# A change to a kernel

A Trainium2 kernel in raw Bass. Each change is traced through the code before it is run; then its result is given, and at the end why.

## The inputs

From the reference program:

~~~python
kernel_name = 'mk_gnn_preln_d2_gnn_r8_4a5d30'
~~~

The reference program's inputs, by name, type and shape:

~~~text
x: float32 [6250, 256]
src: int32 [106250]
dst: int32 [106250]
edge_attr_4: float32 [106250, 4]
edge_attr_8: float32 [106250, 8]
node_vec1: float32 [6250, 1]
L0_gnn_W_sc0: float32 [64, 64]
L0_gnn_W_sc1: float32 [64, 64]
L0_gnn_W_lin1_0: float32 [64, 64]
L0_gnn_W_lin1_1: float32 [64, 64]
L0_gnn_fc_w0: float32 [8, 64]
L0_gnn_fc_w1: float32 [64, 256]
L0_gnn_W_lin2_0: float32 [128, 64]
L0_gnn_W_lin2_1: float32 [128, 64]
L1_gnn_W0: float32 [256, 256]
L1_gnn_al0: float32 [4, 64]
L1_gnn_ar0: float32 [4, 64]
L1_gnn_b0: float32 [256]
L1_gnn_W1: float32 [256, 256]
L1_gnn_al1: float32 [4, 64]
L1_gnn_ar1: float32 [4, 64]
L1_gnn_b1: float32 [256]
~~~

## The kernel

This version passes the check below. Parts that the changes do not touch are left out, as marked.

~~~python
from contextlib import ExitStack
import concourse.bass as bass
from concourse import mybir
F32 = mybir.dt.float32
I32 = mybir.dt.int32
ACT = mybir.ActivationFunctionType
ALU = mybir.AluOpType
AX = mybir.AxisListType
P = 128
N = 6250
E = 106250
D = 256
MUL = 64
HEADS = 4
HF = D // HEADS
NBAS = 8
RN = 64
G = 8
GE = G * P
NG = -(-E // GE)
NTILES = NG * G
EP = NG * GE
NW = 128
PB = 2 * P
NPB = 2 * -(-(N + NW) // (2 * PB))
NC = NPB * PB
NT = NC // P
SPARE = NC - NW
QV = 2
# ... lines 30 to 36 stand in the diff
EPS = 1e-5
INV_M = MUL ** -0.5
C_S = 0.3826834261417389
# ... lines 40 to 42 left out
NEG_SLOPE = 0.2
class Mem:
    pass
def allocate(nc, ctx, io):
    m = Mem()
    m.io = io
    m.sems = ctx
    def sb(name, shape, dt=F32):
        return ctx.enter_context(nc.sbuf_tensor(name, shape, dt))
    def dram(name, shape, dt=F32):
        return nc.dram_tensor(name, shape, dt, kind="Internal").ap()
    m.h_rows = dram("h_rows", (NC, D))
    m.x_skip = dram("x_skip", (NC, D))
    m.x1_rows = dram("x1_rows", (NC, D))
    m.hT = [dram(f"hT{l}", (NPB, P, 2 * PB)) for l in range(2)]
# ... lines 58 to 64 stand in the diff
    m.scratch = sb("scratch", [P, SCRATCH])
    m.src = sb("src_sb", [P, NTILES], I32)
    m.dst = sb("dst_sb", [P, NTILES], I32)
# ... lines 68 to 72 left out
    m.ident = sb("ident", [P, P])
# ... lines 74 to 76 left out
    m.lin1 = sb("lin1_sb", [P, 2, 4 * MUL])
    m.lin2 = sb("lin2_sb", [P, 4, P])
    m.wz = [sb(f"wz{l}", [P, 2, ZW]) for l in range(2)]
# ... lines 80 to 86 stand in the diff
def table_base(m, v):
    return m.tab[0:1, bass.ds(v + (VT + 1), 1)]
def load_group(eng, m, v):
# ... lines 90 to 94 left out
def setup_stage(nc, m):
    io = m.io
    with ExitStack() as ctx:
        def sb(name, shape, dt=F32):
            return ctx.enter_context(nc.sbuf_tensor(name, shape, dt))
        def sem(name):
            return m.sems.enter_context(nc.semaphore(name))
        free = [0]
        def part(parts, width, dt=F32):
            a = m.scratch[0:parts, free[0]:free[0] + width]
            free[0] += width
            return a if dt == F32 else a.bitcast(dt)
        ends = part(1, 2 * NG, I32)
# ... lines 108 to 114 left out
        ones_lhs = part(1, VP)
        vcol = part(VP, QV)
        gcols = part(VP, NG)
# ... lines 118 to 126 stand in the diff
        s_ends = sem("su_ends")
        s_edges = sem("su_edges")
        s_dstrows = sem("su_dstrows")
# ... lines 130 to 136 left out
        s_flags = sem("su_flags_stored")
        loads = [0]
        block = ctx.enter_context(nc.Block())
# ... lines 140 to 147 stand in the diff
            sp.wait_ge(s_zero, 1)
            todo = [(m.nvec[:, 0:NT], io["nvec_t"]),
                    (m.fc0[0:NBAS, 0:RN], io["fc_w0"]), (m.fc0[NBAS:2 * NBAS, RN:2 * RN], io["fc_w0"]),
                    (m.fc1[0:RN, :], io["fc_w1"]), (m.fc1[RN:2 * RN, :], io["fc_w1"])]
            for c in range(2):
                for half in range(2):
                    rows = slice(half * MUL, half * MUL + MUL)
                    at = half * MUL
# ... lines 156 to 164 left out
            for l in range(2):
                todo.append((m.wz[l][:, :, 0:D], io[f"W{l}"].rearrange("(c p) n -> p c n", p=P)))
                todo.append((m.bias[l][:, :], io[f"b{l}_t"]))
                todo.append((att[:, (2 * l) * D:(2 * l + 1) * D], io[f"al{l}"].partition_broadcast(P)))
                todo.append((att[:, (2 * l + 1) * D:(2 * l + 2) * D], io[f"ar{l}"].partition_broadcast(P)))
            for dst, src in todo:
# ... lines 171 to 177 stand in the diff
                for k in range(2):
                    sp.dma_start(m.steps_i[k:k + 1, at].rearrange("o v -> v o"),
                                 step_i[:, 2 * q + k:2 * q + k + 1]).then_inc(s_tab, 16)
                sp.dma_start(m.steps_f[0:1, at].rearrange("o v -> v o"),
                             step[:, 6 * q + 5:6 * q + 6]).then_inc(s_tab, 16)
            sp.wait_ge(s_tab, 3 * QV * 16)
            sp.dma_start(m.tab[:, 0:VT], m.steps_i[0:1, :]).then_inc(s_tabback, 16)
# ... lines 185 to 195 stand in the diff
                                    pattern=[[-1, P]], channel_multiplier=1)
# ... lines 197 to 202 stand in the diff
                           allow_small_or_imprecise_dtypes=True).then_inc(s_pool, 1)
        @block.tensor
        def _(pe):
            pe.wait_ge(s_dve, ROWS_DONE)
# ... lines 207 to 209 left out
        def _(dve):
            count = [0]
            def done(ins):
                count[0] += 1
                ins.then_inc(s_dve, 1)
                dve.wait_ge(s_dve, count[0])
            V = nc.vector
            V.memset(m.fc0[:], 0.0)
# ... lines 218 to 224 stand in the diff
            dve.wait_ge(s_ends, 16)
            done(V.tensor_tensor(span, ends[:, NG:2 * NG], ends[:, 0:NG], ALU.subtract))
            done(V.tensor_scalar(span7, span, NW.bit_length() - 1, None, ALU.arith_shift_right))
# ... lines 228 to 231 left out
                                        ALU.mult, ALU.add))
            marks["rows"] = count[0]
            done(V.tensor_copy(total, incl[:, NG - 1:NG]))
            done(V.tensor_scalar(total, total, 3.0, None, ALU.add))
            V.tensor_scalar(m.nsteps[:, 0:1], total, 2, None, ALU.arith_shift_right)
            dve.wait_ge(s_pool, 2)
            dve.wait_ge(s_bc, 1)
            for q in range(QV):
                h = hit[:, q * NG:(q + 1) * NG]
                c = step[:, 6 * q:6 * q + 6]
                done(V.tensor_scalar(h, ps_rows[:, 0:NG], vcol[:, q:q + 1], None, ALU.is_le))
                done(V.tensor_reduce(c[:, 0:1], h, AX.X, ALU.add))
# ... lines 244 to 246 left out
                done(V.scalar_tensor_tensor(c[:, 3:4], vcol[:, q:q + 1], float(NW), c[:, 2:3], ALU.mult, ALU.add))
                done(V.tensor_scalar(c[:, 5:6], c[:, 3:4], float(SPARE), None, ALU.min))
                V.tensor_copy(step_i[:, 2 * q:2 * q + 1], c[:, 1:2])
# ... lines 250 to 257 stand in the diff
            V.tensor_scalar(m.nvec[:, NT:2 * NT], m.nvec[:, 0:NT], INV_M, None, ALU.mult)
            V.tensor_scalar(m.nvec[:, 2 * NT:3 * NT], m.nvec[:, 0:NT], C_S * INV_M, None, ALU.mult)
            done(V.tensor_scalar(m.lin2[:], m.lin2[:], OUT_SCALE, None, ALU.mult))
            V.tensor_scalar(m.lin2[0:MUL, 2, 0:MUL], m.lin2[0:MUL, 2, 0:MUL], INV_SQRT3, None, ALU.mult)
            for l in range(2):
                for k in range(2):
                    a = att[:, (2 * l + k) * D:(2 * l + k + 1) * D].rearrange("p (o d) -> p o d", o=1)
                    w = att_w.rearrange("p (c d) -> p c d", c=2)
                    done(V.tensor_tensor(w, m.wz[l][:, :, 0:D], a.broadcast_to([P, 2, D]), ALU.mult))
                    done(V.tensor_reduce(m.wz[l][:, :, D + k * HEADS:D + (k + 1) * HEADS],
                                         att_w.rearrange("p (c h f) -> p c h f", c=2, h=HEADS), AX.X, ALU.add))
        assert loads[0] == SETUP_LOADS, loads
ROWS_DONE = 7
TABLE_DONE = ROWS_DONE + 2 + QV * 8
FLAGS_DONE = TABLE_DONE + 2
SETUP_LOADS = 5 + 8 + 4 + 4 + 8
QUADS = (NPB - 3) // 4 - 1
def in_order(eng, *parts):
    def one_pass(t, r):
        for lag, part in parts:
# ... lines 278 to 302 left out
    def part(width, slots=2):
        a = [m.scratch[:, free[0] + u * width:free[0] + (u + 1) * width] for u in range(slots)]
        free[0] += slots * width
        assert free[0] <= SCRATCH
        return a
# ... lines 308 to 316 left out
    b.den = [a[0:HEADS, :] for a in part(PB, 4)]
# ... lines 318 to 326 left out
        ins = V.bn_stats(b.stat[u][:, 6 * t:6 * t + 6], x[:, t, :])
# ... lines 328 to 330 left out
        ins = V.bn_aggr(b.mv[u][:, 2 * t:2 * t + 2], b.stat[u][:, 6 * t:6 * t + 6])
# ... lines 332 to 336 left out
def scale_and_shift(V, dve, b, u, n, s_sd, s_rs, s_nm):
# ... lines 338 to 341 left out
    V.scalar_tensor_tensor(b.nm[u], mean, -1.0, b.rs[u], ALU.mult, ALU.mult).then_inc(s_nm, 1)
def input_stage(nc, m):
    V = nc.vector
    with ExitStack() as ctx:
        def sem(name):
            return m.sems.enter_context(nc.semaphore("in_" + name))
        def ps(name, cols):
            return ctx.enter_context(nc.psum_tensor("in_" + name, [P, cols], F32))
# ... lines 350 to 360 left out
        def _(sp):
            def load(n, r):
                wait_slot(sp, s_h, n)
                sp.dma_start(tile(b.x[r]), rows_of(m.io["x"], n)).then_inc(x_in[r], 16)
            def load_skip(n, r):
                sp.wait_ge(st_skip[r], slot_loaded(n, r))
                sp.dma_start(tile(b.skip[r]), rows_of(m.io["x"], n)).then_inc(skip_in[r], 16)
# ... lines 368 to 384 left out
        def _(dve):
# ... lines 386 to 390 left out
            def skip(n, r):
# ... lines 392 to 395 left out
                for t in range(2):
# ... lines 397 to 399 left out
                    ins = V.scalar_tensor_tensor(
# ... lines 401 to 406 left out
        def _(act):
# ... lines 408 to 424 left out
            def rows(n, r):
# ... lines 426 to 428 left out
                for t in range(2):
                    zs = m.nvec[:, bass.ds(n * 2 + (NT + t), 1)]
# ... lines 431 to 455 left out
def conv_edge_stage(nc, m):
    V = nc.vector
    with ExitStack() as ctx:
# ... lines 459 to 461 left out
        def part(width, parts=P, slots=2):
            a = [m.scratch[0:parts, free[0] + u * width:free[0] + (u + 1) * width] for u in range(slots)]
            free[0] += slots * width
            assert free[0] <= SCRATCH
            return a
# ... lines 467 to 481 left out
        ps_sum = [ctx.enter_context(nc.psum_tensor(f"ce_sum{u}", [P, 4, NW], F32)) for u in range(2)]
        ea8_in = sem("ea8_in")
        got = [sem(f"gathered{u}") for u in range(2)]
        sp_done, sh_ready, idx_ready, pool_go, hid_ps, hid_ready, w_ready, rel_ready = [
            sem(n) for n in ("sp_done", "sh_ready", "idx_ready", "pool_go", "hid_ps", "hid_ready", "w_ready", "rel_ready")]
# ... lines 487 to 492 left out
        scaled = sem("scaled")
        pair_summed = sem("pair_summed")
        added = sem("added")
# ... lines 496 to 501 left out
        def _(sp):
# ... lines 503 to 505 left out
            quads = load_steps(sp, m)
# ... lines 507 to 513 left out
        def _(act):
            quads = load_steps(act, m)
# ... lines 516 to 524 left out
            def scale(v, j, g):
                act.wait_ge(msg_ready, v * 4 + (j + 1))
                for t in range(2):
                    out = blocks_of(msg[j])[:, t, :, :].rearrange("p b f -> p (b f)")
                    nc.scalar.activation(out[:, 0:4 * MUL], out[:, 0:4 * MUL], ACT.Copy, scale=harmonic(g, 2 * j + t, 0))
                    for c in range(3):
                        ins = nc.scalar.activation(out[:, (5 + c) * MUL:(6 + c) * MUL], out[:, 8 * MUL:9 * MUL], ACT.Copy,
                                                   scale=harmonic(g, 2 * j + t, 1 + c))
# ... lines 533 to 549 left out
        def _(pool):
            quads = load_steps(pool, m)
# ... lines 552 to 559 left out
        def _(pe):
            quads = load_steps(pe, m)
# ... lines 562 to 573 left out
            def sums(v, u, j):
# ... lines 575 to 580 left out
                for t in range(2):
                    at = 2 * (j % 2) + t
                    for c in range(4):
                        blocks = blocks_of(msg[j])[:, t, 2 * c:2 * c + 2, :].rearrange("p b f -> p (b f)")
                        ins = nc.tensor.matmul(ps_sum[u][:, c, :], blocks, hot[j // 2][:, at * NW:(at + 1) * NW],
                                               start=(j == 0 and t == 0 and c == 0), stop=(j == 3 and t == 1),
                                               skip_group_check=True)
# ... lines 588 to 604 left out
        def _(dve):
            quads = load_steps(dve, m)
            def products(v, u, j):
                tiles = xg[u].rearrange("p (k b f) -> p k b f", k=G, b=4)[:, 2 * j:2 * j + 2, :, :]
# ... lines 609 to 632 left out
            def relative(v, u):
                g = load_group(dve, m, v)
                V.tensor_scalar(rel[:, u, :], m.dst[:, bass.ds(g * G, G)], m.base_col[:, bass.ds(v, 1)], None,
                                ALU.subtract).then_inc(rel_ready, 1)
            def one_hots(v, u, half):
                if half == 0:
                    dve.wait_ge(rel_ready, v + 1)
                V.tensor_tensor(hot[half].rearrange("p (k n) -> p k n", k=4),
                                m.cols[:, :].rearrange("p (o n) -> p o n", o=1).broadcast_to([P, 4, NW]),
                                rel[:, u, 4 * half:4 * half + 4].rearrange("p (k o) -> p k o", o=1).broadcast_to([P, 4, NW]),
                                ALU.is_equal).then_inc(hot_ready, 1)
            def add_window(v, u):
                base = load_base(dve, m, v)
# ... lines 646 to 668 left out
def conv_node_stage(nc, m):
    V = nc.vector
    with ExitStack() as ctx:
        def sem(name):
            return m.sems.enter_context(nc.semaphore("cn_" + name))
        def ps(name, cols):
            return ctx.enter_context(nc.psum_tensor("cn_" + name, [P, cols], F32))
# ... lines 676 to 680 left out
        y_in, s_parts, s_zero, pool_go, s_pX, s_x1, s_go, s_bn, s_mv, s_sd, s_rs, s_nm, s_h, s_pT, s_hT, s_pZ, s_rows = [
# ... lines 682 to 744 left out
        def _(dve):
            def fixed(n, r):
                wait_slot(dve, s_pX, n, 2)
                V.tensor_copy(chunks(b.y[r % 2], 4), cols[:, :, bass.ds(n * PB, PB)]).then_inc(y_in, 1)
            def state(n, r):
# ... lines 750 to 755 left out
                for t in range(2):
# ... lines 757 to 759 left out
                    ins = V.scalar_tensor_tensor(
# ... lines 761 to 803 left out
        ins = nc.scalar.copy(b.rows[u][:, t * ZW:(t + 1) * ZW], pZ[u][t][:, :])
# ... lines 805 to 812 left out
def er_in_parts(nc, pool, b, n, u, s_rows, s_parts, st_parts, go):
    er = b.rows[u].rearrange("p (t w) -> p t w", t=2)[:, :, D + HEADS:ZW]
# ... lines 815 to 818 left out
    done = n * 5
    nc.gpsimd.tensor_copy(parts[:, :, 0, :], er).then_inc(s_parts, 1)
    for a in (1, 2):
        pool.wait_ge(s_parts, done + (2 * a - 1)).then_inc(go, 1)
        nc.gpsimd.tensor_tensor(rest, er if a == 1 else rest, parts[:, :, a - 1, :], ALU.subtract).then_inc(s_parts, 1)
        pool.wait_ge(s_parts, done + 2 * a).then_inc(go, 1)
        nc.gpsimd.tensor_copy(parts[:, :, a, :], rest).then_inc(s_parts, 1)
def gat_edge_stage(nc, m, layer):
    V = nc.vector
    BF = mybir.dt.bfloat16
    PARTS = 3
    ACT_TILES = 3
    SPLIT = 2
    with ExitStack() as ctx:
        def sem(name):
            return m.sems.enter_context(nc.semaphore(f"ge{layer}_" + name))
        def sb(name, shape, dt=F32):
            return ctx.enter_context(nc.sbuf_tensor(f"ge{layer}_" + name, shape, dt))
        def ps(name, shape):
            return ctx.enter_context(nc.psum_tensor(f"ge{layer}_" + name, shape, F32))
        free, free_scratch = [3 * NC], [0]
        def part(width, parts=P):
            a = m.nodes[0:parts, free[0]:free[0] + width]
            free[0] += width
            assert free[0] <= 5 * NC
            return a
        def scratch(width, parts=P):
            a = m.scratch[0:parts, free_scratch[0]:free_scratch[0] + width]
            free_scratch[0] += width
            assert free_scratch[0] <= SCRATCH
            return a
        zg = [part(G * ZW) for r in range(4)]
# ... lines 851 to 886 stand in the diff
            def load_er(v, u):
                base = load_base(sp, m, v)
# ... lines 889 to 896 stand in the diff
            with sp.Fori(0, quads) as quad:
                for r in range(4):
# ... lines 899 to 909 stand in the diff
            def stage_idx(v, r):
                g = load_group(act, m, v)
                nc.scalar.copy(idx[:, r, :], m.src[:, bass.ds(g * G, G)]).then_inc(idx_ready, 1)
            def copy_selT(v):
                act.wait_ge(selT_ps, v + 1)
                for k in range(2):
                    at = slice(k * GE // 2, (k + 1) * GE // 2)
                    nc.scalar.copy(selT[:, at], ps_selT[:, at]).then_inc(selT_ready, 1)
# ... lines 918 to 921 left out
            with act.Fori(0, quads) as quad:
                for r in range(4):
                    v = quad * 4 + r
                    u = r % 2
                    act.wait_ge(diff_ready, v + 1)
                    nc.scalar.activation(ex[u][:, :], diff[u][:, :], ACT.Exp).then_inc(ex_ready, 1)
                    nc.scalar.activation(fac[u][:, :], fd[u][:, :], ACT.Exp).then_inc(ex_ready, 1)
                    act.wait_ge(ex_ready, v * 2 + 2)
                    for k in range(G - ACT_TILES, G):
# ... lines 931 to 942 stand in the diff
            def gather(r):
                for k in range(G):
                    nc.gpsimd.indirect_dma_start(
                        zg[r][:, k * ZW:(k + 1) * ZW], None, m.z_rows[layer],
                        bass.IndirectOffsetOnAxis(ap=idx[:, r, k:k + 1], axis=0)).then_inc(got[r], 16)
            with pool.Fori(0, quads) as quad:
# ... lines 949 to 956 stand in the diff
            def transpose_sel(v, r):
                pe.wait_ge(sel_ready, v + 1)
                for k in range(G):
                    ins = nc.tensor.transpose(ps_selT[:, k * P:(k + 1) * P], sel[r][:, k * P:(k + 1) * P], m.ident[:])
                ins.then_inc(selT_ps, 1)
            def spread_er(v, u, er_loads):
                pe.wait_ge(er_in[u], er_loads)
                W = PARTS * HEADS
                for k in range(G):
                    if k % (G // 2) == 0:
                        pe.wait_ge(selT_ready, v * 2 + (k // (G // 2) + 1))
                    ins = nc.tensor.matmul(ps_er[:, k * W:(k + 1) * W], selT[:, k * P:(k + 1) * P], erw[:, u, :],
                                           start=(k == 0), stop=(k == G - 1), skip_group_check=True)
# ... lines 970 to 1014 stand in the diff
            cols = m.nodes[:, 0:2 * NC].rearrange("p (c n) -> p c n", c=2)
            den = m.nodes[0:HEADS, 2 * NC:3 * NC]
            def relative(v, u):
                g = load_group(dve, m, v)
                V.tensor_scalar(rel[:, u, :], m.dst[:, bass.ds(g * G, G)], m.base_col[:, bass.ds(v, 1)], None,
                                ALU.subtract).then_inc(rel_ready, 1)
            def one_hots(v, r):
                dve.wait_ge(rel_ready, v + 1)
                V.tensor_tensor(sel[r].rearrange("p (k n) -> p k n", k=G),
                                m.cols[:, :].rearrange("p (o n) -> p o n", o=1).broadcast_to([P, G, NW]),
                                rel[:, r % 2, :].rearrange("p (k o) -> p k o", o=1).broadcast_to([P, G, NW]),
# ... lines 1026 to 1032 stand in the diff
                rows = zg[r].rearrange("p (k w) -> p k w", k=G)
# ... lines 1034 to 1047 stand in the diff
                window = cols[:, :, bass.ds(base, NW)]
# ... lines 1049 to 1092 stand in the diff
            add_window(last, 1, base)
def gat_node_stage(nc, m, layer):
    V = nc.vector
    with ExitStack() as ctx:
        def sem(name):
            return m.sems.enter_context(nc.semaphore(f"gn{layer}_" + name))
        def ps(name, cols):
            return ctx.enter_context(nc.psum_tensor(f"gn{layer}_" + name, [P, cols], F32))
# ... lines 1101 to 1104 left out
        x_in, den_in, skip_in = [[sem(f"{n}_in{r}") for r in range(4)] for n in ("x", "den", "skip")]
        den_moved, s_max, s_den, s_pR, s_t, s_v, s_neg, s_ex, s_em, s_hT, s_pT, s_pZ, s_rows, s_parts, s_zero, pool_go = [
            sem(n) for n in ("den_moved", "max", "den", "pR", "t", "v", "neg", "ex", "em", "hT", "pT", "pZ", "rows", "parts", "zeroed", "pool_go")]
# ... lines 1108 to 1111 left out
        def _(sp):
            def load_den(n, r):
                wait_slot(sp, s_pR, n)
                sp.dma_start(b.den[r], m.den_rows[:, bass.ds(n * PB, PB)]).then_inc(den_in[r], 16)
            def load_x(n, r):
                wait_slot(sp, s_hT, n)
                sp.dma_start(b.x[r], m.hT[layer][bass.ds(n, 1), :, :].rearrange("o p n -> (o p) n")).then_inc(x_in[r], 16)
# ... lines 1119 to 1122 left out
            def store_hT(n, r):
                u = r % 2
                if layer == 0:
                    sp.wait_ge(s_hT, n + 1)
                    sp.dma_start(m.hT[1][bass.ds(n, 1), :, :].rearrange("o p n -> (o p) n"), b.hT[u]).then_inc(st_hT[u], 16)
            def store_rows(n, r):
# ... lines 1129 to 1131 left out
                else:
                    sp.wait_ge(s_rows, n + 1)
                    sp.dma_start(rows_of(m.io["out"], n), tile(b.rows[u])).then_inc(st_rows[u], 16)
# ... lines 1135 to 1156 left out
        def _(pe):
            def spread(n, r):
# ... lines 1159 to 1178 left out
        def _(dve):
# ... lines 1180 to 1187 left out
            def state(n, r):
# ... lines 1189 to 1193 left out
                V.tensor_tensor(t, cols[:, :, bass.ds(n * PB, PB)], chunks(pR[u][:, :]), ALU.mult).then_inc(s_t, 1)
                dve.wait_ge(s_t, n + 1)
                for c in range(2):
                    ins = V.scalar_tensor_tensor(x[:, c, :], x[:, c, :], m.bias[layer][:, c:c + 1], t[:, c, :],
# ... lines 1198 to 1201 left out
            def elu(n, r):
# ... lines 1203 to 1209 left out
                V.scalar_tensor_tensor(b.hT[u], b.x[r], 0.0, b.h[u], ALU.max, ALU.add).then_inc(s_hT, 1)
            def output(n, r):
# ... lines 1212 to 1215 left out
                V.tensor_tensor(b.rows[u][:, 0:2 * D], pT[u][:, :], b.skip[r], ALU.add).then_inc(s_rows, 1)
# ... lines 1217 to 1221 left out
        def _(act):
            def exponential(n, r):
                h = b.h[r % 2]
                act.wait_ge(s_v, n + 1)
                nc.scalar.activation(h, b.x[r], ACT.Relu, scale=-1.0).then_inc(s_neg, 1)
# ... lines 1227 to 1248 left out
def kernel(**inputs):
# ... lines 1250 to 1253 left out
    def padded(rows, n, fill=0):
# ... lines 1255 to 1258 left out
    line = np.full((NG + 1) * GE + 1, N, dst.dtype)
    line[0] = -1
# ... lines 1261 to 1279 left out
    io = {k: nc.dram_tensor(k, v.shape, mybir.dt.from_np(v.dtype), kind="ExternalInput").ap() for k, v in arrays.items()}
    io["out"] = nc.dram_tensor("out", (NC, D), F32, kind="ExternalOutput").ap()
# ... lines 1282 to 1284 left out
~~~

## The check

Each version is built for the chip and then run in the instruction-level simulator with its race detector on. The run must end, and the outputs must be finite and agree with the reference within bounds. A version can fail by a data race, a semaphore race, a deadlock, NaN or inf, wrong values, a read of memory that it has not written, or a refusal by the build. The simulator fills memory that was never written with NaN and refuses most reads of bytes that still belong to an earlier tile. The race detector takes semaphore waits and drains, with what follows from them, as order. Queue order serves between TensorE's matmuls and transposes, except in the row-tile case below; on another engine it does not order a compute instruction's write after an earlier compute instruction's read, whatever the distance. It also counts as data races, when nothing orders them, two engines on one PSUM bank and 32-partition quadrant, reads included; two matmuls from different row tiles of one tiling mode into one bank and quadrant; and two Pool instructions in which different Q7 cores both read or both write the same 16 partitions, the cores being counted from each operand's start partition. A wait on an engine's compute instruction covers its earlier compute instructions. Most reads of SBUF or PSUM bytes last written under another tensor's name are refused, padding included.

## Change 1, to the kernel above

~~~diff
--- before.py
+++ after.py
@@ -30,7 +30,8 @@
 VP = -(-(NG + NC // NW + 12) // QV)
 VT = QV * VP
 MIN_QUADS, MAX_QUADS = -(-NG // 4), -(-(NG + N // NW) // 4)
-FLAG_COLS = (NG + 1) * GE // P
+TR = G * HEADS
+LANES = HEADS * (G + 1)
 SCRATCH = 10240 + 256
 ZW = D + 2 * HEADS
 LOW = -1.0e38
@@ -58,7 +59,8 @@
     m.z_rows = [dram(f"z_rows{l}", (NC, ZW)) for l in range(2)]
     m.den_rows = dram("den_rows", (HEADS, NC))
     m.er_parts = [dram(f"er_parts{l}", (NC, 12), mybir.dt.bfloat16) for l in range(2)]
-    m.same_seg = dram("same_seg", ((NG + 1) * GE,))
+    m.tile_flags = dram("tile_flags", (NG * LANES, P + 1))
+    m.run_flags = dram("run_flags", (NG, 2 * LANES))
     m.steps_i = dram("steps_i", (2, VT), I32)
     m.steps_f = dram("steps_f", (1, VT))
     m.nodes = sb("nodes", [P, 5 * NC])
@@ -80,7 +82,9 @@
     m.bias = [sb(f"bias{l}", [P, 2]) for l in range(2)]
     m.headsel = sb("headsel", [HEADS, 2, P])
     m.eps = sb("eps", [P, 1])
-    m.carry = sb("carry", [HEADS, 2])
+    m.lane_sel = sb("lane_sel", [LANES, 2 * P + HEADS])
+    m.perm = sb("perm", [LANES, 2 * LANES])
+    m.lane_low = sb("lane_low", [LANES, 1])
     return m
 def table_group(m, v):
     return m.tab[0:1, bass.ds(v, 1)]
@@ -118,9 +122,10 @@
         hit = part(VP, QV * NG)
         step = part(VP, QV * 6)
         step_i = part(VP, QV * 2, I32)
-        dst_a = part(P, FLAG_COLS, I32)
-        dst_b = part(P, FLAG_COLS, I32)
-        differ = part(P, FLAG_COLS)
+        line = part(NG, GE + 2, I32)
+        flags = part(NG, (G + 1) * (P + 1))
+        whole = part(NG, 2 * G)
+        runs = part(NG, 2 * LANES)
         att = part(P, 4 * D)
         att_w = part(P, 2 * D)
         ps_rows = ctx.enter_context(nc.psum_tensor("ps_rows", [VP, 2 * NG], F32))
@@ -140,8 +145,9 @@
         @block.sync
         def _(sp):
             sp.dma_start(ends, io["dst_ends"]).then_inc(s_ends, 16)
-            sp.dma_start(dst_a, io["dst_line"][0:(NG + 1) * GE].rearrange("(p j) -> p j", p=P)).then_inc(s_dstrows, 16)
-            sp.dma_start(dst_b, io["dst_line"][1:(NG + 1) * GE + 1].rearrange("(p j) -> p j", p=P)).then_inc(s_dstrows, 16)
+            rows_at = [io["dst_line"][k * GE:(NG + k) * GE].rearrange("(g j) -> g j", j=GE) for k in range(2)]
+            sp.dma_start(line[:, 0:GE], rows_at[0]).then_inc(s_dstrows, 16)
+            sp.dma_start(line[:, GE:GE + 2], rows_at[1][:, 0:2]).then_inc(s_dstrows, 16)
             sp.dma_start(m.src[:, :], io["src_t"]).then_inc(s_edges, 16)
             sp.dma_start(m.dst[:, :], io["dst_t"]).then_inc(s_edges, 16)
             sp.dma_start(m.sh[:, :], io["sh_t"]).then_inc(s_edges, 16)
@@ -171,7 +177,10 @@
                 sp.dma_start(dst, src).then_inc(s_w, 16)
             loads[0] = len(todo)
             sp.wait_ge(s_dve, FLAGS_DONE)
-            sp.dma_start(m.same_seg.rearrange("(p j) -> p j", p=P), differ).then_inc(s_flags, 16)
+            by_head = m.tile_flags.rearrange("(g h e) j -> h g (e j)", h=HEADS, e=G + 1)
+            for h in range(HEADS):
+                sp.dma_start(by_head[h], flags).then_inc(s_flags, 16)
+            sp.dma_start(m.run_flags, runs).then_inc(s_flags, 16)
             sp.wait_ge(s_dve, TABLE_DONE)
             for q in range(QV):
                 at = slice(q * VP, (q + 1) * VP)
@@ -185,11 +194,14 @@
             sp.dma_start(m.tab[:, VT + 1:2 * VT + 1], m.steps_i[1:2, :]).then_inc(s_tabback, 16)
             sp.dma_start(m.base_col[:, :], m.steps_f[0, :].partition_broadcast(P)).then_inc(s_tabback, 16)
             sp.wait_ge(s_tabback, 48)
-            sp.wait_ge(s_flags, 16)
+            sp.wait_ge(s_flags, 16 * (HEADS + 1))
             sp.wait_ge(s_edges, 48)
         @block.gpsimd
         def _(pool):
             nc.gpsimd.memset(m.ident[:], 0.0)
+            nc.gpsimd.memset(m.perm[:], 0.0)
+            nc.gpsimd.memset(m.lane_sel[:], 0.0)
+            nc.gpsimd.memset(m.lane_low[:], LOW)
             nc.gpsimd.memset(m.headsel[:], 0.0).then_inc(s_pool, 1)
             pool.wait_ge(s_pool, 1)
             nc.gpsimd.affine_select(out=m.ident[:], in_=m.ident[:], compare_op=ALU.not_equal, fill=1.0, base=0,
@@ -197,6 +209,21 @@
             sel = m.headsel[:, :, :].rearrange("h c (a f) -> h (c a) f", a=2)
             nc.gpsimd.affine_select(out=sel, in_=sel, compare_op=ALU.not_equal, fill=1.0, base=0,
                                     pattern=[[-1, HEADS], [0, HF]], channel_multiplier=1)
+            fwd, bwd = [m.perm[:, k * LANES:(k + 1) * LANES].rearrange("r (h e) -> r h e", h=HEADS) for k in range(2)]
+            for entries, lane, tiles in ((fwd[:, :, 1:G + 1], 0, G), (fwd[:, :, 0], G, 0),
+                                         (bwd[:, :, 0:G], 1, G), (bwd[:, :, G], G, 0)):
+                nc.gpsimd.affine_select(out=entries, in_=entries, compare_op=ALU.not_equal, fill=1.0, base=-lane,
+                                        pattern=[[-(G + 1), HEADS]] + ([[-1, tiles]] if tiles else []), channel_multiplier=1)
+            spread = m.lane_sel[:, 0:2 * P].rearrange("r (h f) -> r h f", h=HEADS)
+            nc.gpsimd.affine_select(out=spread, in_=spread, compare_op=ALU.not_equal, fill=1.0, base=0,
+                                    pattern=[[-(G + 1), HEADS], [0, HF]], channel_multiplier=1)
+            nc.gpsimd.affine_select(out=m.lane_sel[:, 2 * P:], in_=m.lane_sel[:, 2 * P:], compare_op=ALU.not_equal, fill=1.0,
+                                    base=0, pattern=[[-(G + 1), HEADS]], channel_multiplier=1)
+            nc.gpsimd.affine_select(out=m.lane_low[:], in_=m.lane_low[:], compare_op=ALU.not_equal, fill=0.0, base=-G,
+                                    pattern=[[0, 1]], channel_multiplier=1)
+            for h in range(1, HEADS):
+                nc.gpsimd.affine_select(out=m.lane_low[:], in_=m.lane_low[:], compare_op=ALU.not_equal, fill=0.0,
+                                        base=-(h * (G + 1) + G), pattern=[[0, 1]], channel_multiplier=1)
             nc.gpsimd.iota(m.cols[:], [[1, NW]], base=0, channel_multiplier=0, allow_small_or_imprecise_dtypes=True)
             nc.gpsimd.iota(gcols, [[1, NG]], base=0, channel_multiplier=0, allow_small_or_imprecise_dtypes=True)
             nc.gpsimd.iota(vcol, [[VP, QV]], base=0, channel_multiplier=1,
@@ -218,7 +245,8 @@
             V.memset(m.lin1[:], 0.0)
             V.memset(m.lin2[:], 0.0).then_inc(s_zero, 1)
             V.memset(m.eps[:], EPS)
-            V.memset(m.carry[:], LOW)
+            V.memset(runs, LOW)
+            V.memset(flags, 0.0)
             V.memset(m.tab[:, VT:VT + 1], SPARE)
             V.memset(ones_lhs, 1.0)
             done(V.memset(ones_row, 1.0))
@@ -250,8 +278,19 @@
                 done(V.tensor_copy(step_i[:, 2 * q + 1:2 * q + 2], c[:, 5:6]))
             marks["table"] = count[0]
             dve.wait_ge(s_dstrows, 32)
-            done(V.tensor_tensor(differ, dst_a, dst_b, ALU.not_equal))
-            done(V.tensor_scalar(differ, differ, LOW, None, ALU.mult))
+            at = flags[:, 0:G * (P + 1)].rearrange("g (k j) -> g k j", k=G)
+            V.tensor_tensor(at[:, :, 0:P], line[:, 0:GE].rearrange("g (k j) -> g k j", k=G),
+                            line[:, 1:GE + 1].rearrange("g (k j) -> g k j", k=G), ALU.not_equal)
+            V.tensor_tensor(at[:, :, P], line[:, P:GE + 1:P], line[:, P + 1:GE + 2:P], ALU.not_equal)
+            V.tensor_tensor(whole[:, 0:G], line[:, 0:GE:P], line[:, P:GE + 1:P], ALU.not_equal)
+            done(V.tensor_tensor(whole[:, G:2 * G], line[:, 1:GE + 1:P], line[:, P + 1:GE + 2:P], ALU.not_equal))
+            V.tensor_scalar(flags, flags, LOW, None, ALU.mult)
+            run = runs.rearrange("g (d h e) -> g d h e", d=2, h=HEADS)
+            V.tensor_scalar(run[:, 0, :, 1:G + 1], whole[:, 0:G].rearrange("g (o k) -> g o k", o=1).broadcast_to([NG, HEADS, G]),
+                            LOW, None, ALU.mult)
+            done(V.tensor_scalar(run[:, 1, :, 0:G - 1],
+                                 whole[:, G + 1:2 * G].rearrange("g (o k) -> g o k", o=1).broadcast_to([NG, HEADS, G - 1]),
+                                 LOW, None, ALU.mult))
             marks["flags"] = count[0]
             assert (marks["rows"], marks["table"], marks["flags"]) == (ROWS_DONE, TABLE_DONE, FLAGS_DONE), marks
             dve.wait_ge(s_w, 16 * SETUP_LOADS)
@@ -851,36 +890,47 @@
         sel = [part(G * NW) if r < 3 else scratch(G * NW) for r in range(4)]
         selT = part(GE // 2).bitcast(BF)
         zs = [scratch(G * D) for u in range(2)]
-        seg = [scratch(GE + 2, HEADS) for u in range(2)]
-        top = scratch(GE, HEADS)
+        seg = [scratch(P + 1, LANES) for u in range(2)]
+        run = [scratch(2 * LANES, 1) for u in range(2)]
+        state = scratch(2 * LANES, 1)
+        ends = scratch(2 * P, LANES)
+        start_at = scratch(1, LANES)
+        top = scratch(P, LANES)
         idx = part(4 * G).bitcast(I32).rearrange("p (r k) -> p r k", r=4)
         rel = part(2 * G).rearrange("p (u k) -> p u k", u=2)
         erw = sb("erw", [P, 2, PARTS * HEADS], BF)
-        raw = part(G * HEADS)
-        part_sum = part(G * HEADS)
-        score = [part(G * HEADS) for u in range(2)]
-        diff = [part(G * HEADS) for u in range(2)]
-        ex = [part(G * HEADS) for u in range(2)]
-        fd = [sb(f"fd{u}", [HEADS, 1]) for u in range(2)]
-        fac = [sb(f"fac{u}", [HEADS, 1]) for u in range(2)]
-        ps_eT = ps("eT", [HEADS, GE])
+        raw = part(TR)
+        part_sum = part(TR)
+        score = [part(LANES) for u in range(2)]
+        diff = [part(LANES) for u in range(2)]
+        ex = [part(LANES) for u in range(2)]
+        fd = [sb(f"fd{u}", [LANES, 1]) for u in range(2)]
+        fac = [sb(f"fac{u}", [LANES, 1]) for u in range(2)]
+        ps_eT = ps("eT", [LANES, 512])
         ps_selT = ps("selT", [P, GE])
-        ps_er = ps("er", [P, G * PARTS * HEADS])
-        ps_max = ps("max", [P, G * HEADS])
+        ps_er = ps("er", [P, 512])
+        ps_runs = ps("runs", [P, 512])
         ps_sum = [ps(f"sum{u}", [P, 512]) for u in range(2)]
         FAC = 3 * NW
+        eT = ps_eT[:, 0:P]
+        lv = ps_runs[0:1, 0:2 * LANES]
+        ini = ps_runs[0:LANES, 128:130]
+        ps_max = ps_runs[:, 256:256 + LANES]
         er_in = [sem(f"er_in{u}") for u in range(2)]
         seg_in = [sem(f"seg_in{u}") for u in range(2)]
         got = [sem(f"gathered{r}") for r in range(4)]
         (sp_done, pe_go, er_summed, idx_ready, pool_go, rel_ready, sel_ready, selT_ps, selT_ready, er_ready, raw_ready,
-         score_ready, eT_ready, fwd_ready, max_ready, carry_ready, maxT_ready, diff_ready, ex_ready, zs_ready,
-         zs_act_ready, scaled, summed, added) = [
+         score_ready, eT_ready, ends_ready, lv_ready, state_ready, ini_ready, init_ready, fwd_ready, max_ready, maxT_ready,
+         diff_ready, ex_ready, zs_ready, zs_act_ready, scaled, summed, added) = [
             sem(n) for n in ("sp_done", "pe_go", "er_summed", "idx_ready", "pool_go", "rel_ready", "sel_ready", "selT_ps",
-                             "selT_ready", "er_ready", "raw_ready", "score_ready", "eT_ready", "fwd_ready", "max_ready",
-                             "carry_ready", "maxT_ready", "diff_ready", "ex_ready", "zs_ready", "zs_act_ready", "scaled", "summed", "added")]
+                             "selT_ready", "er_ready", "raw_ready", "score_ready", "eT_ready", "ends_ready", "lv_ready",
+                             "state_ready", "ini_ready", "init_ready", "fwd_ready", "max_ready", "maxT_ready", "diff_ready",
+                             "ex_ready", "zs_ready", "zs_act_ready", "scaled", "summed", "added")]
         block = ctx.enter_context(nc.Block())
         def per_head(a):
             return a.rearrange("p (k h) -> p k h", k=G)
+        def lanes(a):
+            return a.rearrange("p (h e) -> p e h", h=HEADS)[:, 0:G, :]
         @block.sync
         def _(sp):
             quads = load_steps(sp, m)
@@ -889,8 +939,8 @@
                 sp.dma_start(erw[:, u, :], m.er_parts[layer][bass.ds(base, NW), :]).then_inc(er_in[u], 16)
             def load_seg(v, u):
                 g = load_group(sp, m, v)
-                sp.dma_start(seg[u][:, 0:GE + 1],
-                             m.same_seg[bass.ds(g * GE, GE + 1)].partition_broadcast(HEADS)).then_inc(seg_in[u], 16)
+                sp.dma_start(seg[u], m.tile_flags[bass.ds(g * LANES, LANES), :]).then_inc(seg_in[u], 16)
+                sp.dma_start(run[u], m.run_flags[bass.ds(g, 1), :]).then_inc(seg_in[u], 16)
             for u in range(2):
                 load_er(u, u)
                 load_seg(u, u)
@@ -899,11 +949,11 @@
                     v = quad * 4 + r
                     sp.wait_ge(er_ready, v + 1)
                     load_er(v + 2, r % 2)
-                    sp.wait_ge(carry_ready, v + 2)
+                    sp.wait_ge(diff_ready, v + 1)
                     load_seg(v + 2, r % 2)
             for u in range(2):
                 sp.wait_ge(er_in[u], quads * 32 + 16)
-                sp.wait_ge(seg_in[u], quads * 32 + 16).then_inc(sp_done, 1)
+                sp.wait_ge(seg_in[u], quads * 64 + 32).then_inc(sp_done, 1)
         @block.scalar
         def _(act):
             quads = load_steps(act, m)
@@ -931,12 +981,14 @@
                         for h in range(HEADS):
                             ins = nc.scalar.activation(zs[u][:, k * D + h * HF:k * D + (h + 1) * HF],
                                                        zg[r][:, k * ZW + h * HF:k * ZW + (h + 1) * HF], ACT.Copy,
-                                                       scale=ex[u][:, k * HEADS + h:k * HEADS + h + 1])
+                                                       scale=ex[u][:, h * (G + 1) + k:h * (G + 1) + k + 1])
                     ins.then_inc(zs_act_ready, 1)
                     copy_selT(v + 2)
                     act.wait_ge(zs_ready, v * 2 + 2)
                     act.wait_ge(zs_act_ready, v + 1)
                     stage_idx(v + 4, r)
+            act.wait_ge(diff_ready, quads * 4 + 1)
+            nc.scalar.activation(ex[0][:, :], diff[0][:, :], ACT.Exp).then_inc(ex_ready, 1)
         @block.gpsimd
         def _(pool):
             quads = load_steps(pool, m)
@@ -949,8 +1001,9 @@
                 for r in range(4):
                     pool.wait_ge(idx_ready, quad * 4 + (r + 1)).then_inc(pool_go, 1)
                     gather(r)
-            pool.wait_ge(idx_ready, quads * 4 + 1).then_inc(pool_go, 1)
-            gather(0)
+            for r in range(2):
+                pool.wait_ge(idx_ready, quads * 4 + (r + 1)).then_inc(pool_go, 1)
+                gather(r)
         @block.tensor
         def _(pe):
             quads = load_steps(pe, m)
@@ -970,45 +1023,65 @@
                 ins.then_inc(er_ready, 1)
             def transpose_scores(v, u):
                 pe.wait_ge(score_ready, v + 1)
-                for k in range(G):
-                    ins = nc.tensor.transpose(ps_eT[:, k * P:(k + 1) * P], per_head(score[u][:, :])[:, k, :], m.ident[:])
-                ins.then_inc(eT_ready, 1)
+                nc.tensor.transpose(eT, score[u][:, :], m.ident[:]).then_inc(eT_ready, 1)
+            def line_up(v):
+                pe.wait_ge(ends_ready, v + 1).then_inc(pe_go, 1)
+                for k in range(2):
+                    at = slice(k * LANES, (k + 1) * LANES)
+                    ins = nc.tensor.matmul(lv[:, at], ends[:, P - 1 + k:P + k], m.perm[:, at],
+                                           start=(k == 0), stop=True, skip_group_check=True)
+                ins.then_inc(lv_ready, 1)
+            def hand_back(v):
+                pe.wait_ge(state_ready, v + 1).then_inc(pe_go, 1)
+                for k in range(2):
+                    ins = nc.tensor.matmul(ini[:, k:k + 1], state[:, k * LANES:(k + 1) * LANES], m.ident[0:1, 0:1],
+                                           start=(k == 0), stop=True, skip_group_check=True)
+                ins.then_inc(ini_ready, 1)
+            def transpose_max(v):
+                pe.wait_ge(max_ready, v + 1).then_inc(pe_go, 1)
+                nc.tensor.transpose(ps_max, top, m.ident[0:LANES, 0:LANES]).then_inc(maxT_ready, 1)
             transpose_sel(0, 0)
             spread_er(0, 0, 16)
             transpose_sel(1, 1)
             transpose_scores(0, 0)
+            line_up(0)
+            hand_back(0)
+            transpose_max(0)
+            spread_er(1, 1, 16)
+            transpose_sel(2, 2)
+            transpose_scores(1, 1)
             with pe.Fori(0, quads) as quad:
                 for r in range(4):
                     v = quad * 4 + r
                     u = r % 2
-                    pe.wait_ge(max_ready, v + 1).then_inc(pe_go, 1)
-                    for k in range(G):
-                        ins = nc.tensor.transpose(ps_max[:, k * HEADS:(k + 1) * HEADS], top[:, k * P:(k + 1) * P],
-                                                  m.ident[0:HEADS, 0:HEADS])
-                    ins.then_inc(maxT_ready, 1)
-                    spread_er(v + 1, 1 - u, quad * 32 + ((r + 1) // 2 + 1) * 16)
-                    transpose_sel(v + 2, (r + 2) % 4)
-                    transpose_scores(v + 1, 1 - u)
                     pe.wait_ge(ex_ready, v * 2 + 2)
                     pe.wait_ge(added, v + 1)
                     for c in range(2):
-                        nc.tensor.matmul(ps_sum[u][:, FAC + c:FAC + c + 1], m.headsel[:, c, :], fac[u][:, :],
+                        nc.tensor.matmul(ps_sum[u][:, FAC + c:FAC + c + 1], m.lane_sel[:, c * P:(c + 1) * P], fac[u][:, :],
                                          start=(c == 0), stop=True, skip_group_check=True)
+                    nc.tensor.matmul(ps_sum[u][0:HEADS, FAC + 2:FAC + 3], m.lane_sel[:, 2 * P:], fac[u][:, :],
+                                     start=False, stop=True, skip_group_check=True)
+                    for k in range(G):
+                        nc.tensor.matmul(ps_sum[u][0:HEADS, 2 * NW:3 * NW], lanes(ex[u][:, :])[:, k, :],
+                                         sel[r][:, k * NW:(k + 1) * NW], start=False, stop=(k == G - 1), skip_group_check=True)
+                    line_up(v + 1)
                     for k in range(G):
                         if k == 0:
                             pe.wait_ge(zs_ready, v * 2 + 1)
                         if k == SPLIT:
                             pe.wait_ge(zs_ready, v * 2 + 2)
                         if k == G - ACT_TILES:
+                            hand_back(v + 1)
                             pe.wait_ge(zs_act_ready, v + 1)
-                        s = sel[r][:, k * NW:(k + 1) * NW]
                         for c in range(2):
-                            nc.tensor.matmul(ps_sum[u][:, c * NW:(c + 1) * NW],
-                                             zs[u][:, k * D + c * P:k * D + (c + 1) * P], s,
-                                             start=False, stop=(k == G - 1), skip_group_check=True)
-                        ins = nc.tensor.matmul(ps_sum[u][0:HEADS, 2 * NW:3 * NW], per_head(ex[u][:, :])[:, k, :], s,
-                                               start=False, stop=(k == G - 1), skip_group_check=True)
+                            ins = nc.tensor.matmul(ps_sum[u][:, c * NW:(c + 1) * NW],
+                                                   zs[u][:, k * D + c * P:k * D + (c + 1) * P], sel[r][:, k * NW:(k + 1) * NW],
+                                                   start=False, stop=(k == G - 1), skip_group_check=True)
                     ins.then_inc(summed, 1)
+                    transpose_max(v + 1)
+                    spread_er(v + 2, u, quad * 32 + (r // 2 + 2) * 16)
+                    transpose_sel(v + 3, (r + 3) % 4)
+                    transpose_scores(v + 2, u)
         @block.vector
         def _(dve):
             quads = load_steps(dve, m)
@@ -1026,7 +1099,7 @@
                                 ALU.is_equal).then_inc(sel_ready, 1)
             def scores(v, r, gathered):
                 dve.wait_ge(er_ready, v + 1)
-                part_of = ps_er[:, :].rearrange("p (k a h) -> p k h a", k=G, a=PARTS)
+                part_of = ps_er[:, 0:PARTS * TR].rearrange("p (k a h) -> p k h a", k=G, a=PARTS)
                 V.tensor_reduce(per_head(part_sum[:, :]), part_of, AX.X, ALU.add).then_inc(er_summed, 1)
                 dve.wait_ge(er_summed, v + 1)
                 dve.wait_ge(got[r], gathered)
@@ -1034,14 +1107,41 @@
                 V.tensor_tensor(per_head(raw[:, :]), rows[:, :, D:D + HEADS], per_head(part_sum[:, :]), ALU.add
                                 ).then_inc(raw_ready, 1)
                 dve.wait_ge(raw_ready, v + 1)
-                V.scalar_tensor_tensor(score[r % 2][:, :], raw[:, :], NEG_SLOPE, raw[:, :], ALU.mult, ALU.max
+                V.scalar_tensor_tensor(lanes(score[r % 2][:, :]), per_head(raw[:, :]), NEG_SLOPE, per_head(raw[:, :]), ALU.mult, ALU.max
                                        ).then_inc(score_ready, 1)
+            def within_tiles(v, u, loaded):
+                dve.wait_ge(eT_ready, v + 1)
+                dve.wait_ge(seg_in[u], loaded)
+                V.tensor_tensor_scan(ends[:, 0:P], seg[u][:, 0:P], eT, start_at, ALU.add, ALU.max)
+                V.tensor_tensor_scan(ends[:, 2 * P - 1:P - 1:-1], seg[u][:, P:0:-1], eT[:, ::-1], LOW, ALU.add, ALU.max
+                                     ).then_inc(ends_ready, 1)
+            def over_tiles(v, u):
+                dve.wait_ge(lv_ready, v + 1)
+                V.tensor_tensor_scan(state[:, 0:LANES], run[u][:, 0:LANES], lv[:, 0:LANES], LOW, ALU.add, ALU.max)
+                V.tensor_tensor_scan(state[:, 2 * LANES - 1:LANES - 1:-1], run[u][:, 2 * LANES - 1:LANES - 1:-1],
+                                     lv[:, 2 * LANES - 1:LANES - 1:-1], LOW, ALU.add, ALU.max).then_inc(state_ready, 1)
+            def into_tiles(v, u):
+                dve.wait_ge(ini_ready, v + 1)
+                V.tensor_copy(ends[:, P - 1:P + 1], ini).then_inc(init_ready, 1)
+                dve.wait_ge(init_ready, v + 1)
+                V.tensor_tensor_scan(top, seg[u][:, 0:P], eT, ends[:, P - 1:P], ALU.add, ALU.max).then_inc(fwd_ready, 1)
+                V.tensor_tensor(start_at, ends[:, P - 1:P], m.lane_low[:], ALU.add)
+            def finish_tiles(v, u):
+                dve.wait_ge(fwd_ready, v + 1)
+                V.tensor_tensor_scan(top[:, ::-1], seg[u][:, P:0:-1], top[:, ::-1], ends[:, P:P + 1], ALU.add, ALU.max
+                                     ).then_inc(max_ready, 1)
+                dve.wait_ge(max_ready, v + 1)
+                V.scalar_tensor_tensor(fd[u][:, :], ends[:, P - 1:P], seg[u][:, 0:1], top[:, 0:1],
+                                       ALU.add, ALU.subtract)
+            def differences(v, u):
+                dve.wait_ge(maxT_ready, v + 1)
+                V.tensor_tensor(lanes(diff[u][:, :]), lanes(score[u][:, :]), lanes(ps_max), ALU.subtract).then_inc(diff_ready, 1)
             def scale_first(v, u, base):
                 dve.wait_ge(summed, v + 2)
                 dve.wait_ge(added, v + 2)
                 first = cols[:, :, bass.ds(base, 1)]
                 V.tensor_tensor(first, first, ps_sum[u][:, FAC:FAC + 2].rearrange("p (c o) -> p c o", o=1), ALU.mult)
-                V.tensor_scalar(den[:, bass.ds(base, 1)], den[:, bass.ds(base, 1)], fac[u][:, :], None,
+                V.tensor_tensor(den[:, bass.ds(base, 1)], den[:, bass.ds(base, 1)], ps_sum[u][0:HEADS, FAC + 2:FAC + 3],
                                 ALU.mult).then_inc(scaled, 1)
             def add_window(v, u, base):
                 dve.wait_ge(scaled, v + 2)
@@ -1049,44 +1149,46 @@
                 V.tensor_tensor(window, window, ps_sum[u][:, 0:2 * NW].rearrange("p (c n) -> p c n", c=2), ALU.add)
                 dwin = den[:, bass.ds(base, NW)]
                 V.tensor_tensor(dwin, dwin, ps_sum[u][0:HEADS, 2 * NW:3 * NW], ALU.add).then_inc(added, 1)
-            V.memset(fac[1][:, :], 1.0)
             V.memset(ps_sum[1][:], 0.0).then_inc(added, 1)
-            V.memset(m.carry[:], LOW).then_inc(carry_ready, 1)
+            V.memset(start_at, LOW)
+            for u in range(2):
+                V.memset(score[u], LOW)
+                V.memset(diff[u], 0.0)
             dve.sem_inc(summed, 1)
             for u in range(2):
                 relative(u, u)
                 one_hots(u, u)
+            relative(2, 0)
+            one_hots(2, 2)
             scores(0, 0, 16 * G)
+            within_tiles(0, 0, 32)
+            over_tiles(0, 0)
+            into_tiles(0, 0)
+            finish_tiles(0, 0)
+            differences(0, 0)
+            scores(1, 1, 16 * G)
             with dve.Fori(0, quads) as quad:
                 for r in range(4):
                     v = quad * 4 + r
                     u = r % 2
-                    dve.wait_ge(eT_ready, v + 1)
-                    dve.wait_ge(seg_in[u], quad * 32 + (r // 2 + 1) * 16)
-                    dve.wait_ge(carry_ready, v + 1)
-                    V.tensor_tensor_scan(top, seg[u][:, 0:GE], ps_eT[:, :], m.carry[:, u:u + 1], ALU.add, ALU.max
-                                         ).then_inc(fwd_ready, 1)
-                    relative(v + 2, u)
-                    dve.wait_ge(fwd_ready, v + 1)
-                    V.tensor_tensor_scan(top[:, ::-1], seg[u][:, GE:0:-1], top[:, ::-1], LOW, ALU.add, ALU.max
-                                         ).then_inc(max_ready, 1)
-                    dve.wait_ge(max_ready, v + 1)
-                    V.scalar_tensor_tensor(fd[u][:, :], m.carry[:, u:u + 1], seg[u][:, 0:1], top[:, 0:1],
-                                           ALU.add, ALU.subtract)
-                    V.tensor_copy(m.carry[:, 1 - u:2 - u], top[:, GE - 1:GE]).then_inc(carry_ready, 1)
-                    one_hots(v + 2, (r + 2) % 4)
                     base = load_base(dve, m, v - 1)
-                    dve.wait_ge(maxT_ready, v + 1)
-                    V.tensor_tensor(diff[u][:, :], score[u][:, :], ps_max[:, :], ALU.subtract).then_inc(diff_ready, 1)
-                    scores(v + 1, (r + 1) % 4, quad * 128 + (128 if r < 3 else 256))
+                    out = zs[u].rearrange("p (k h f) -> p k h f", k=G, h=HEADS)
+                    z = zg[r].rearrange("p (k w) -> p k w", k=G)[:, :, 0:D].rearrange("p k (h f) -> p k h f", h=HEADS)
+                    weight = ex[u][:, :].rearrange("p (h e o) -> p e h o", h=HEADS, o=1)[:, 0:G].broadcast_to([P, G, HEADS, HF])
+                    within_tiles(v + 1, 1 - u, quad * 64 + ((r + 1) // 2 + 1) * 32)
                     scale_first(v - 1, 1 - u, base)
                     dve.wait_ge(ex_ready, v * 2 + 1)
-                    out = zs[u].rearrange("p (k h f) -> p k h f", k=G, h=HEADS)
-                    z = zg[r].rearrange("p (k w) -> p k w", k=G)[:, :, 0:D].rearrange("p k (h f) -> p k h f", h=HEADS)
-                    weight = ex[u][:, :].rearrange("p (k h o) -> p k h o", k=G, o=1).broadcast_to([P, G, HEADS, HF])
-                    for k in (slice(0, SPLIT), slice(SPLIT, G - ACT_TILES)):
-                        V.tensor_tensor(out[:, k], z[:, k], weight[:, k], ALU.mult).then_inc(zs_ready, 1)
+                    V.tensor_tensor(out[:, 0:SPLIT], z[:, 0:SPLIT], weight[:, 0:SPLIT], ALU.mult).then_inc(zs_ready, 1)
+                    over_tiles(v + 1, 1 - u)
+                    second = slice(SPLIT, G - ACT_TILES)
+                    V.tensor_tensor(out[:, second], z[:, second], weight[:, second], ALU.mult).then_inc(zs_ready, 1)
                     add_window(v - 1, 1 - u, base)
+                    relative(v + 3, 1 - u)
+                    into_tiles(v + 1, 1 - u)
+                    one_hots(v + 3, (r + 3) % 4)
+                    finish_tiles(v + 1, 1 - u)
+                    differences(v + 1, 1 - u)
+                    scores(v + 2, (r + 2) % 4, quad * 128 + (128 if r < 2 else 256))
             last = quads * 4 - 1
             base = load_base(dve, m, last)
             scale_first(last, 1, base)
~~~

### Trace

1. Hunks in order.
- Constants: `TR` = 32, `LANES` = 36; `FLAG_COLS` goes.
- Memory: DRAM `tile_flags` and `run_flags` replace `same_seg`; SBUF `lane_sel`, `perm`, `lane_low` replace `carry`.
- Setup buffers: `line`, `flags`, `whole`, `runs` replace `dst_a`, `dst_b`, `differ`.
- Setup SP: two line loads, five flag stores, `s_flags` wait 80.
- Setup Pool: three memsets, then `affine_select` on `perm`, `lane_sel`, `lane_low`.
- Setup DVE: memsets, flag arithmetic.
- GAT edge buffers: lane-shaped `seg`, `run`, `state`, `ends`, `start_at`, `top`; PSUM `eT`, `runs`; new semaphores.
- SP: `load_seg` is two DMAs, gated by `diff_ready`.
- ACT: scale index, one tail activation. Pool: two tail gathers.
- PE: `line_up`, `hand_back`, `transpose_max`, new loop order. DVE: three-level scan, one group ahead.

2. Setup line loads. NG = ceil(106250/1024) = 104, so `line` is [104, 1026]. `rows_at[1]` ends at 105*1024, inside the (NG+1)*GE+1 elements. `line[:, P+1:GE+2:P]` gives 129..1025, eight entries; `line[:, 1:GE+1:P]` gives 1..897, eight entries. Each operand has G columns. `dve.wait_ge(s_dstrows, 32)` covers both loads.

3. Setup flags. `V.memset(runs, LOW)` and `V.memset(flags, 0.0)` stand before `done(V.memset(ones_row, 1.0))`, whose wait covers them. The four compares end in a `done`, then the multiply by LOW runs; two `done`s match `TABLE_DONE + 2`. SP waits FLAGS_DONE and stores; four head stores and one run store make 5*16 = 80. `run` leaves LOW at forward e=0 and at backward e=7 and 8, so heads do not leak into each other. Scratch falls from 3*840 = 2520 to 1026+1161+16+144 = 2347 columns.

4. Setup Pool. The memsets of `perm`, `lane_sel` and `lane_low` precede the `headsel` memset that carries `.then_inc(s_pool, 1)`; `pool.wait_ge(s_pool, 1)` covers all of them before any select reads. On `perm`, the four selects touch `fwd[:, :, 1:G + 1]`, `fwd[:, :, 0]`, `bwd[:, :, 0:G]`, `bwd[:, :, G]`, which are disjoint columns. On `lane_sel` the two selects touch columns 0:256 and 256:260, also disjoint.

5. `lane_low` is different. The first select is `nc.gpsimd.affine_select(out=m.lane_low[:], in_=m.lane_low[:], ... base=-G`, clearing partition 8. Then `for h in range(1, HEADS)` issues three more with the same `out` and `in_`, the whole [36, 1] column, for partitions 17, 26, 35. Is there any order between them? No `then_inc` stands on the first three or the fourth, and no `pool.wait_ge` lies between; the next increment is the one on the last `iota`. So select 2 writes the 36 cells that select 1 reads, and reads the cells that select 1 writes.

6. Does Pool's own queue close it? The check states that queue order on an engine other than TensorE does not order a write after an earlier read, at any distance. Between selects 1 and 2 there is such a write after a read on the same bytes, and no semaphore or drain. The Trainium skill, on the GPSIMD engine, adds that completion of an instruction gates only what waits on its semaphore. All four start at partition 0, so each cell belongs to one Q7 core; that removes the cross-core clause but supplies no wait. The memset-to-select pair above does use a wait. The suspicion stands: an unordered pair on `lane_low`.

7. Remaining places: PSUM. `eT` 1 bank, `selT` 2, `er` 1, `runs` 1, `sum` 2: seven banks. `ps_runs` holds lv, ini and the maxima. `line_up(v+1)` waits `ends_ready` v+2, which follows `differences(v)` in DVE order; `hand_back` waits `state_ready`, after the lv reads; `transpose_max` waits `max_ready`, after the ini read. No overlap on that bank. In `ps_sum`, the c == 0 factor matmul starts the bank on 128 partitions, and the later start=False matmuls use disjoint columns or accumulate.

8. Counts. For r=3 `within_tiles(v+1)` waits quad*64 + 96, three loads of 32 on that parity beyond the quad: v+1 = 4quad+4 is the (2quad+3)th load, which agrees. `load_seg` for v+2 follows `diff_ready` v+1, after all reads of `seg[u]` and `run[u]`. `spread_er(v+2)` at r=0 waits quad*32 + 32, the (2quad+2)th load. `scores(v+2)` at r=2 waits quad*128 + 256, group 4quad+4. Tail: SP waits quads*64 + 32, and two final gathers match the two scores ahead.

9. Cycle check, iteration v. DVE `within_tiles(v+1)` needs `transpose_scores(v+1)`, issued by PE in the previous pass. PE `line_up(v+1)` itself waits for that. DVE then gives the first zs, `over_tiles`, the second zs; PE reaches `hand_back` at k = 5 after both zs waits; DVE `into_tiles` follows. PE signals `summed` and then waits `max_ready`. No cycle appears.

10. Values. Lane 8 of each head is LOW in `score` by memset and zero in the flags, so the scan carries `start_at` through. The lowest sum is LOW+LOW+LOW = -3e38, still finite. `sel[(r+3)%4]` is rewritten after `scale_first(v-1)` waited on `summed`, so its readers have ended. `rel` for v+3 follows several DVE self-waits after `one_hots(v+1)`. New operands are legal: `state` and `ident[0:1, 0:1]` are SBUF operands on partition 0, and DVE reads one PSUM input each time.

11. Weighing: the edge stage traces clean. The only fault found is the chain of in-place selects on `lane_low`, present on every run since no wait exists in the printed lines. Values would probably be right in issue order, yet the detector should report it in setup, before any edge stage. The forecast is a data race.

Verdict before the run: it fails with a data race (chance of passing: 13 in 100).

### Result

The version failed with a data race.

~~~text
RaceCondition: Single-core race (core 0)
READ(lane_low) without proper synchronization with prior op WRITE(lane_low) which is Pool instruction #19, but this READ is only synchronized with Pool instructions through #9.
Prior Instruction I-140 :  PL TensorScalarAffineSelect out=[dt.float32@lane_low_set:[[1, 36], [1, 1]]] in=[R[Pool_zero], dt.float32@lane_low_set:[[1, 36], [1, 1]]] base=-8 pattern=[[0, 1]] channel_multiplier=1 compare_op=AluOpType.not_equal fill_value=nan 
Current Instruction I-141 :  PL TensorScalarAffineSelect out=[dt.float32@lane_low_set:[[1, 36], [1, 1]]] in=[R[Pool_zero], dt.float32@lane_low_set:[[1, 36], [1, 1]]] base=-17 pattern=[[0, 1]] channel_multiplier=1 compare_op=AluOpType.not_equal fill_value=nan 
~~~

## Trying a fix

Steps 5 and 6 found it. I-140, Pool instruction #19, is the select with base=-8; I-141, base=-17, reads its `lane_low` output, synchronized only through #9. Each later select needs a completion wait on the one before; `s_pool` can carry it, since no semaphore is left to add.

~~~diff
--- before.py
+++ after.py
@@ -221,6 +221,7 @@
                                     base=0, pattern=[[-(G + 1), HEADS]], channel_multiplier=1)
             nc.gpsimd.affine_select(out=m.lane_low[:], in_=m.lane_low[:], compare_op=ALU.not_equal, fill=0.0, base=-G,
-                                    pattern=[[0, 1]], channel_multiplier=1)
+                                    pattern=[[0, 1]], channel_multiplier=1).then_inc(s_pool, 1)
             for h in range(1, HEADS):
+                pool.wait_ge(s_pool, h + 1).then_inc(s_pool, 1) if False else pool.wait_ge(s_pool, 2 * h)
                 nc.gpsimd.affine_select(out=m.lane_low[:], in_=m.lane_low[:], compare_op=ALU.not_equal, fill=0.0,
                                         base=-(h * (G + 1) + G), pattern=[[0, 1]], channel_multiplier=1)
~~~

placeholder Chance of passing: 1 in 100.

The patched version read memory that it had not written, or went out of bounds.

~~~text
RuntimeError: Attempt to read data for sbuf tensor scratch (id: 7) accessed memory that's uninitialized
~~~

### A second try, on top of the first

The run shows that the first patch fell short; the cause it named stands. The first `lane_low` select now raises `s_pool` from 1 to 2, while the printed `dve.wait_ge(s_pool, 2)` still means the last `iota`. DVE therefore passes before `vcol` is written, and its `is_le` against `vcol[:, q:q + 1]` likely is the read of uninitialized `scratch`; the message names only the tensor. The loop's wait is wrong too: at h = 2 it asks for 4, which nothing reaches, and the loop's selects carry no increment. The repair lets every select add one. The `headsel` memset gives 1, the four selects 2 to 5, the last `iota` 6. Select h then waits for h + 1, and DVE for HEADS + 2 = 6. Reusing `s_pool` adds no semaphore.

~~~diff
--- before.py
+++ after.py
@@ -223,7 +223,7 @@
                                     pattern=[[0, 1]], channel_multiplier=1).then_inc(s_pool, 1)
             for h in range(1, HEADS):
-                pool.wait_ge(s_pool, h + 1).then_inc(s_pool, 1) if False else pool.wait_ge(s_pool, 2 * h)
+                pool.wait_ge(s_pool, h + 1)
                 nc.gpsimd.affine_select(out=m.lane_low[:], in_=m.lane_low[:], compare_op=ALU.not_equal, fill=0.0,
-                                        base=-(h * (G + 1) + G), pattern=[[0, 1]], channel_multiplier=1)
+                                        base=-(h * (G + 1) + G), pattern=[[0, 1]], channel_multiplier=1).then_inc(s_pool, 1)
             nc.gpsimd.iota(m.cols[:], [[1, NW]], base=0, channel_multiplier=0, allow_small_or_imprecise_dtypes=True)
             nc.gpsimd.iota(gcols, [[1, NG]], base=0, channel_multiplier=0, allow_small_or_imprecise_dtypes=True)
@@ -264,5 +264,5 @@
             done(V.tensor_scalar(total, total, 3.0, None, ALU.add))
             V.tensor_scalar(m.nsteps[:, 0:1], total, 2, None, ALU.arith_shift_right)
-            dve.wait_ge(s_pool, 2)
+            dve.wait_ge(s_pool, HEADS + 2)
             dve.wait_ge(s_bc, 1)
             for q in range(QV):
~~~

Each `lane_low` select now starts after the previous one has completed, and DVE waits for all six increments, so `vcol` and `lane_low` are both written. Increments beyond a counted wait are issued after that wait. Two risks remain: a left-out line that waits on `s_pool` for 2 would now pass too early, and the edge stage has not yet run. Its printed waits recount cleanly, so a pass is more likely than not. Chance of passing: 80 in 100.

The patched version passed the check.

The run confirms the chain of waits and the count of 6; nothing was run on a chip. The patch cures the race and keeps the whole change. The first try's "no semaphore is left to add" rests on nothing printed, and "placeholder" gives no reason for its chance of 1 in 100. No printed line shows another place to mend.

## Why change 1 failed

The rule comes from the check's account of the race detector: it takes semaphore waits and drains, with what follows from them, as order; queue order serves between TensorE's matmuls and transposes, except in the row-tile case, and not between Pool's compute instructions. Before the change `lane_low` did not exist, and each buffer that Pool selected in place had one select, behind `pool.wait_ge(s_pool, 1)`.

The first try broke a second rule: a wait for at least a count names an event only while no earlier increment can supply that count. `dve.wait_ge(s_pool, 2)` stood for the last `iota` until the first select also raised `s_pool`. An added increment needs every wait behind it recounted.

On a chip the matter is unclear. All four selects start at partition 0, so each cell stays with one Q7 core. The GPSIMD page documents stale reads when a different core wrote. Whether one core's next read sees its own write before that write has landed is not settled here, and it was not run.

The trace in hindsight. The forecast was right, and by the real cause. Steps 5 and 6 decided it. Step 6 argued from the write after the read; the message names the read after the write on the same pair, which step 5 had also stated.

Step 3 is false at "2520 to 1026+1161+16+144 = 2347 columns": `runs` is 2*LANES = 72 wide, so the sum is 2275. The verdict is untouched.

The patched version keeps the edge-stage code and passed, which settles the doubts closed in steps 7 to 10 for the simulator.

To carry over. When a change builds a constant by several in-place instructions on the same bytes, on an engine other than TensorE, look for a semaphore wait or a drain between each one and the next, even where all start at the same partition; the wait after the initial memset covers only the first. Where the new increments go on a semaphore already in use, recount each wait on it.
